# A change to a kernel

A Trainium2 kernel in raw Bass. Each change is traced through the code before it is run; then its result is given, and at the end why.

## The inputs

From the reference program:

~~~python
kernel_name = 'mk_cond_seq_d4_seqx_r4_a05c5b'
~~~

The reference program's inputs, by name, type and shape:

~~~text
x: float32 [4, 512, 512]
cond_2048: float32 [4, 512]
pos_BxS: int32 [4, 512]
mask_1x1xSxS_ff0: float32 [1, 1, 512, 512]
L0_cond_W_ada: float32 [1024, 512]
L0_cond_b_ada: float32 [1024]
L0_cond_Wq: float32 [512, 512]
L0_cond_Wkd: float32 [128, 512]
L0_cond_Wku: float32 [128, 128]
L0_cond_Wvu: float32 [128, 128]
L0_cond_Wo: float32 [512, 512]
L1_cond_ln1_w: float32 [512]
L1_cond_ln1_tw: float32 [512, 512]
L1_cond_ln2_w: float32 [512]
L1_cond_ln2_tw: float32 [512, 512]
L1_cond_Wq: float32 [512, 512]
L1_cond_Wk: float32 [64, 512]
L1_cond_Wv: float32 [64, 512]
L1_cond_Wo: float32 [512, 512]
L1_cond_Wg: float32 [2048, 512]
L1_cond_Wu: float32 [2048, 512]
L1_cond_Wd: float32 [512, 2048]
L2_cond_Wqkv: float32 [1536, 512]
L2_cond_q_bias: float32 [512]
L2_cond_v_bias: float32 [512]
L2_cond_scale_mul_log: float32 [1, 16, 1, 1]
L2_cond_Wproj: float32 [512, 512]
L2_cond_bproj: float32 [512]
L2_cond_Wada: float32 [3072, 512]
L2_cond_bada: float32 [3072]
L2_cond_Wfc1: float32 [2048, 512]
L2_cond_bfc1: float32 [2048]
L2_cond_Wfc2: float32 [512, 2048]
L2_cond_bfc2: float32 [512]
L3_cond_W1: float32 [8, 64, 256]
L3_cond_b1: float32 [8, 256]
L3_cond_W2: float32 [8, 256, 64]
L3_cond_b2: float32 [8, 64]
L3_cond_emb_W: float32 [512, 1024]
L3_cond_emb_b: float32 [1024]
L3_cond_ln_g: float32 [512]
L3_cond_ln_b: float32 [512]
L3_cond_out_W: float32 [512, 512]
L3_cond_out_b: float32 [512]
~~~

## The kernel

This version passes the check below. Parts that the changes do not touch are left out, as marked.

~~~python
from contextlib import ExitStack
from dataclasses import dataclass
import numpy as np
import concourse.bass as bass
from concourse import mybir
F32 = mybir.dt.float32
F32R = mybir.dt.float32r
I32 = mybir.dt.int32
ALU = mybir.AluOpType
ACT = mybir.ActivationFunctionType
AX_X = mybir.AxisListType.X
P = 128
B, T, D = 4, 512, 512
C = D // P
# ... lines 15 to 20 left out
NAMES = ("pe", "act", "dve", "pool")
class Step:
    n = {}
    def pe(self, k, e, b, at): pass
    def act(self, k, e, b, at): pass
    def dve(self, k, e, b, at): pass
    def pool(self, k, e, b, at): pass
def start_wait(k, e, at, *names, but={}):
    for name in names:
# ... lines 30 to 48 stand in the diff
        inc(e.tensor_scalar(ang, kk, k.freq[:, 0:1], None, ALU.mult))
        for src, parts, out in ((ang, (s.C1, s.C2, s.C3), k.work[:, 4, :]), (r, (s.C1, s.C2), k.work[:, 5, :])):
            inc(e.tensor_scalar(kk, src, 1 / (2 * np.pi), s.MAGIC, ALU.mult, ALU.add))
            inc(e.tensor_scalar(kk, kk, s.MAGIC, None, ALU.subtract))
# ... lines 53 to 76 stand in the diff
        s.i = {}
        for stage, b, name, kind, index in seq:
            s.orders[name].append((stage, b, kind, index))
            s.i[(stage.name, b, kind, index)] = (name, len(s.orders[name]))
        s.n = {n: len(order) for n, order in s.orders.items()}
    def waiter(s, k, at):
        past = dict.fromkeys(NAMES, 0)
        def after(name, b, kind, index):
            who, n = s.i[(name, b, kind, index)]
            if n <= past[who]:
                return []
            past[who] = n
            return [(k.done[who], at[who] + n)]
        return after
    def pe(s, k, e, b, at):
        start_wait(k, e, at, "act", "dve", "pool")
        after = s.waiter(k, at)
        for stage, batch, kind, index in s.orders["pe"]:
            stage.pe(k, e, batch, kind, index, after)
    def act(s, k, e, b, at):
        start_wait(k, e, at, "act", "dve", "pe", "pool")
        after = s.waiter(k, at)
        for stage, batch, kind, index in s.orders["act"]:
            stage.act(k, e, batch, kind, index, after)
    def dve(s, k, e, b, at):
        start_wait(k, e, at, "act", "dve", "pe", "pool")
        after = s.waiter(k, at)
        for stage, batch, kind, index in s.orders["dve"]:
            stage.dve(k, e, batch, kind, index, after)
    def pool(s, k, e, b, at):
        start_wait(k, e, at, "act", "dve", "pe", "pool")
        after = s.waiter(k, at)
# ... lines 109 to 116 stand in the diff
        squares = [("act", "square", c) for c in range(C)]
        scales = [("dve", "scale", c) for c in range(C)]
# ... lines 119 to 128 left out
    def reader(s, kind, index):
        return ("centre", C - 1) if kind == "mean" else ("log", 0)
    def pe(s, k, e, b, kind, i, after):
        bank = s.tab.claim(e, s, b, kind, i, after)
        for due in after(s.name, b, "xsum" if kind == "mean" else "vsum", 2):
            e.wait_ge(*due)
# ... lines 135 to 140 stand in the diff
                        e.wait_ge(*due)
# ... lines 142 to 155 left out
    def act(s, k, e, b, kind, c, after):
# ... lines 157 to 176 left out
        elif kind == "inverse":
            for due in after(s.name, b, "log", 0):
                e.wait_ge(*due)
            ins = e.activation(k.rstd, k.sd, ACT.Exp, scale=-0.5)
# ... lines 181 to 186 stand in the diff
                e.wait_ge(*due)
# ... lines 188 to 191 left out
    def dve(s, k, e, b, kind, c, after):
# ... lines 193 to 203 left out
        else:
            for due in after(s.name, b, "inverse", 0):
                e.wait_ge(*due)
            if s.rms:
                for key in s.h_free(b):
                    for due in after(*key):
# ... lines 210 to 215 stand in the diff
                                         op0=ALU.mult, op1=ALU.mult)
# ... lines 217 to 224 left out
class SideLinear:
    def __init__(s, name, groups):
        s.name, s.groups = name, groups
    def beats(s, b):
        return [[("pe", "mm", g), (group.by, "put", g)] for g, group in enumerate(s.groups)]
    def reader(s, kind, g):
        return ("put", g)
    def pe(s, k, e, b, kind, g, after):
        group = s.groups[g]
        bank = s.tab.claim(e, s, b, kind, g, after)
        if group.load and b == 0:
            e.wait_ge(*group.load)
        for columns, lhsT, rhs, start, stop, needs in group.mats(b):
            for key in needs:
                for due in after(*key):
                    e.wait_ge(*due)
            mm = e.matmul(bank[:, columns], lhsT, rhs, start=start, stop=stop)
        mm.then_inc(k.done["pe"], 1)
    def put_waits(s, e, b, g, after):
        for due in after(s.name, b, "mm", g):
            e.wait_ge(*due)
        for key in s.groups[g].free(b) if s.groups[g].free else ():
            for due in after(*key):
                e.wait_ge(*due)
    def act(s, k, e, b, kind, g, after):
        s.put_waits(e, b, g, after)
        s.groups[g].put(e, b, s.tab.at[(s.name, b, "mm", g)]).then_inc(k.done["act"], 1)
    def dve(s, k, e, b, kind, g, after):
# ... lines 253 to 259 stand in the diff
                for g in range(len(s.tiles(b)))]
    def reader(s, kind, g):
        return ("sin", g)
    def pe(s, k, e, b, kind, g, after):
# ... lines 264 to 269 stand in the diff
            e.wait_ge(*due)
# ... lines 271 to 286 stand in the diff
                e.wait_ge(*due)
# ... lines 288 to 291 left out
class SideQK:
    def __init__(s, name, z, ready):
        s.name, s.z, s.ready = name, z, ready
    def beats(s, b):
        tiles = [(w, c) for c in range(C) for w in range(2)]
# ... lines 297 to 300 left out
    def reader(s, kind, index):
        return ("guard", 0) if kind == "sum" else ("scale", index)
# ... lines 303 to 340 left out
            ins = e.tensor_scalar(k.sd, s.tab.at[(s.name, b, "sum", 1)], 1e-24, None, ALU.max)
# ... lines 342 to 352 left out
    def __init__(s, name, up, down, hide, y, b1, b2, loaded, x_ready, hide_free, y_free):
        s.name, s.up, s.down, s.hide, s.y, s.b1, s.b2 = name, up, down, hide, y, b1, b2
        s.loaded, s.x_ready, s.hide_free, s.y_free = loaded, x_ready, hide_free, y_free
# ... lines 356 to 364 left out
    def reader(s, kind, index):
        return ("gelu", index) if kind == "up" else ("put", index)
# ... lines 367 to 370 left out
        bank = s.tab.claim(e, s, b, kind, index, after)
# ... lines 372 to 408 left out
    def dve(s, k, e, b, kind, index, after):
        for due in after(s.name, b, "down", index):
            e.wait_ge(*due)
        for key in s.y_free(b):
            for due in after(*key):
                e.wait_ge(*due)
        e.tensor_scalar(s.y(b, index), s.tab.at[(s.name, b, "down", index)], s.b2[:, index:index + 1], None, ALU.add)\
            .then_inc(k.done["dve"], 1)
# ... lines 417 to 422 left out
        s.prob_fresh, s.turned_fresh = prob_fresh, turned_fresh
        s.k_loaded, s.biased = k_loaded, bias_loaded is not None
# ... lines 425 to 439 left out
        c, _, i, hl = s.units[u]
# ... lines 441 to 490 left out
    def reader(s, kind, u):
        return {"scores": (s.released, u), "turn": ("copy", u), "spread": ("divide", u), "values": ("out", u // 2)}[kind]
    def copy_waits(s, e, k, b, u, after):
        for due in after(s.name, b, "turn", u):
# ... lines 495 to 500 left out
        for key in s.turned_fresh if b == 0 else ():
# ... lines 502 to 504 left out
        _, ip, i, hl = s.units[u]
# ... lines 506 to 515 left out
        for key in s.prob_fresh if b == 0 else ():
# ... lines 517 to 571 left out
    tab.at, tab.before, read_by, sums, turns, sides = {}, {}, {}, {}, 0, 0
    for ops, side_banks in segments:
        for stage, b, name, kind, index in ops:
# ... lines 575 to 597 left out
    def claim(e, stage, b, kind, index, after):
        key = (stage.name, b, kind, index)
        if key in tab.before:
            for due in after(*tab.before[key]):
                e.wait_ge(*due)
        return tab.at[key]
    tab.claim = claim
    return Woven([op for ops, _ in segments for op in ops])
def fold(parts, *streams):
    behind = {}
    for first, last, beats in streams:
        for i, ops in enumerate(beats):
            behind.setdefault(first + (2 * i + 1) * (last - first) // (2 * len(beats)), []).extend(ops)
    return [op for i, ops in enumerate(parts) for op in ops + behind.get(i, [])]
def weave(tab, mains, sides, opening=(), closing=()):
# ... lines 613 to 623 left out
    for m, count in enumerate(per):
# ... lines 625 to 627 left out
    seen = [0] * (len(mains) + 1)
# ... lines 629 to 636 left out
    def turn(t, i):
        for h, b, u in units(t)[i:i + 1]:
            seq.append((h, b, "pe", "turn", u))
# ... lines 640 to 681 left out
    def __init__(s, name, h, high, low, ready, free):
        s.name, s.h, s.high, s.low, s.ready, s.free = name, h, high, low, ready, free
    def beats(s, b):
        return [[("act", "high", c), ("dve", "low", c)] for c in range(C)]
    def act(s, k, e, b, kind, c, after):
        for due in after(*s.ready(b, c)):
            e.wait_ge(*due)
        for key in s.free(b):
            for due in after(*key):
                e.wait_ge(*due)
        e.activation(s.high(b, c), s.h(b, c), ACT.Copy).then_inc(k.done["act"], 1)
    def dve(s, k, e, b, kind, c, after):
        for due in after(s.name, b, "high", c):
            e.wait_ge(*due)
        for key in s.free(b):
            for due in after(*key):
                e.wait_ge(*due)
        e.tensor_tensor(s.low(b, c), s.h(b, c), s.high(b, c).bitcast(F32), ALU.subtract).then_inc(k.done["dve"], 1)
# ... lines 700 to 702 left out
        s.name, s.gated, s.W, s.pieces, s.staged, s.loaded = name, gated, W, pieces, staged, loaded
# ... lines 704 to 708 left out
        s.steps = [(0, 0), (0, 1), (1, 0), (1, 1), (0, 2), (0, 3), (1, 2), (1, 3)] + \
# ... lines 710 to 736 left out
    def bank(s, kind, index):
        return s.ups * index[1] + index[2] if kind == "up" else 4 + index[1] % 2
    def reader(s, kind, index):
        if kind == "up":
            return ("gate" if s.gated and index[2] else "act", index[:2])
        return ("add", index)
    def pe(s, k, e, b, kind, index, after):
        bank = s.tab.claim(e, s, b, kind, index, after)
# ... lines 745 to 769 left out
        for key in [(s.name, b, "down", (st - 2, C - 1))] if st >= 2 else s.hidden_free:
# ... lines 771 to 793 left out
        if kind in ("high", "low"):
# ... lines 795 to 839 left out
def conditioned_stack(nc, a, out):
    ctx = ExitStack()
    with ctx:
        def sb(name, shape, dt=F32):
            return ctx.enter_context(nc.sbuf_tensor("sb_" + name, shape, dt))
        def sem(name):
            return ctx.enter_context(nc.semaphore(name))
        k = Kit()
        psum = ctx.enter_context(nc.psum_tensor("banks", [P, 8, 512], F32))
        k.bank = lambda i: psum[:, i, :]
        x = sb("x", [P, C, B, T])
        k.hN = sb("hN", [P, C, T])
# ... lines 852 to 854 left out
        k.ident = sb("ident", [P, P])
        k.ones = sb("ones", [P, P])
        k.strip = sb("strip", [P, 2, 32])
        k.freq = sb("freq", [P, 1])
        k.nmax = sb("nmax", [P, 2, 64])
# ... lines 860 to 866 stand in the diff
        cols = sb("cols", [P, 80])
        eps5 = sb("eps5", [P, 1])
        eps6 = sb("eps6", [P, 1])
        comb = sb("comb", [P, 6, C, B])
        def place(name, offset, shape, dt=F32):
            with ExitStack() as scope:
                if offset:
                    scope.enter_context(nc.sbuf_tensor(f"sb_{name}_offset", [P, offset], F32))
                return scope.enter_context(nc.sbuf_tensor("sb_" + name, shape, dt))
        W = place("W", 0, [P, 8192])
        k.bias = place("bias", 8192, [P, TT, T])
        k.Pr = place("Pr", 10240, [P, 6, T])
        k.R = place("R", 13312, [P, 2, 2, C, T])
        A = place("A", 21504, [P, 2, C, T])
        PT = place("PT", 30464, [P, 2, 4, TT, 2 * P])
        k.cosr = place("cos", 25600, [P, T])
        k.sinr = place("sin", 26112, [P, T])
        k.table = place("table", 26624, [P, 3, T])
# ... lines 885 to 891 stand in the diff
        pair_at = ((13312, 15360), (8192, 21504), (23552, 30464), (32512, 6144))
# ... lines 893 to 896 left out
        tiles = place("tiles", 37632, [P, 2, T])
# ... lines 898 to 910 left out
        low = lambda b, c: HL[b][:, c, :]
# ... lines 912 to 918 stand in the diff
        k.l_pos = sem("l_pos")
        l_vb = sem("l_vb")
        l_cs = sem("l_cs")
        l_wq1 = sem("l_wq1")
        l_k = sem("l_k")
        l_qk2, l_v2, l_wo2 = sem("l_qk2"), sem("l_v2"), sem("l_wo2")
        l_m = [sem(f"l_m{i}") for i in range(2)]
        s_zero = sem("s_zero")
        s_out = sem("s_out")
# ... lines 928 to 931 left out
        hN = lambda b, c: k.hN[:, c, :]
# ... lines 933 to 935 left out
        COLS = [("L1_cond_ln1_w", 4), ("L1_cond_ln2_w", 4), ("L2_cond_q_bias", 4), ("L2_cond_bproj", 4),
                ("L2_cond_bfc1", 16), ("L2_cond_bfc2", 4), ("L3_cond_b1", 16), ("L3_cond_b2", 4),
                ("L3_cond_ln_g", 4), ("L3_cond_ln_b", 4), ("L3_cond_out_b", 4)]
        col, o = {}, 0
# ... lines 940 to 942 left out
        MODB = [("L0_cond_b_ada", 0, 8), ("L2_cond_bada", 16, 24), ("L3_cond_emb_b", 40, 8)]
        def view(w, base, width, n=C):
            return w[:, base:base + n * width].rearrange("p (c m) -> p c m", c=n)
        wq0, wkd, wo0 = view(W, 0, D), view(W, 2048, P), view(W, 2560, D)
# ... lines 947 to 949 left out
        wv2 = [view(W, 2048, D, 2), view(W, 5120, D, 2)]
# ... lines 951 to 1032 stand in the diff
            return [(full, w[:, c, g * P:(g + 1) * P], src(c), c == 0, c == C - 1, needs(c)) for c in range(C)]
        def act_copy(dst, scale=1.0, bias=None):
# ... lines 1035 to 1044 left out
        LAST = 4 * NCH - 1
# ... lines 1046 to 1081 left out
        def post(n, w, gamma=None, free=None, load=None):
# ... lines 1083 to 1092 stand in the diff
                  free=lambda b: [("norm0", b, "var", 0)], load=load0)] + [
# ... lines 1094 to 1098 left out
            Group(lambda b: [(full, wku, latent, True, True, [("proj0", b, "put", 0)])], "act",
# ... lines 1100 to 1114 stand in the diff
                  free=qk_free("heads1"), load=(l_w[1], 48))] + [
            Group(lambda b, g=g: product(wq1, g, hsrc, scaled("norm1", b)), "act",
                  act_copy(lambda b, g=g: rq(b, g), 0.125), free=qk_free("heads1"), load=(l_wq1, 16)) for g in range(C)] + [
            Group(lambda b: [(slice(j * 64, (j + 1) * 64), k.hN[:, c, j * P:(j + 1) * P], wv1[:, c, :], c == 0, c == C - 1,
                              [("norm1", b, "scale", c)]) for j in range(TT) for c in range(C)], "dve",
# ... lines 1120 to 1126 stand in the diff
        post1 = post(1, wo1)
# ... lines 1128 to 1133 left out
        def among(*parts):
            placed = [((2 * i + 1) / (2 * len(part)), n, ops) for n, part in enumerate(parts)
                      for i, ops in enumerate(part)]
            return [ops for _, _, ops in sorted(placed, key=lambda entry: entry[:2])]
# ... lines 1138 to 1144 stand in the diff
            sides01.append(([] if m else pre(1, 0)) + pre(m + 1, 1) + among(late, pre(m + 1, 2), pre(m + 2, 0)) + [[]])
        def mlp_norm(n, A, Bias, before_h, before_t, spare=(), **more):
# ... lines 1147 to 1212 left out
        def among3(step):
# ... lines 1214 to 1220 stand in the diff
                l_m_at[layer].append(seen[n % 2])
# ... lines 1222 to 1226 left out
        def mlp(n, gated, W, staged, pieces, norm, pair, before, hbias=None, gamma=None):
# ... lines 1228 to 1242 left out
        tab = Kit()
        tab.units, tab.groups, tab.group_number = [], [], {}
# ... lines 1245 to 1247 left out
        attention01 = weave(tab, [(heads0, b) for b in range(B)] + [(heads1, b) for b in range(B)], sides01,
                            closing=[[], first[0], [], first[1], first[2], first[3]])
        qk = beats((qk2, 0))
        hidden1 = fold(parts[:start[LAST + 1]], (0, 3, beats((post1, 3))), (2, 3, mlp1.split(1)),
# ... lines 1252 to 1258 left out
        attention2 = weave(tab, [(heads2, b) for b in range(B)], sides2, opening=qk[7:],
                           closing=[[], first[0], [], first[1]])
        hidden2 = fold(parts, (0, 2, beats((pair2, 1))), (0, 4, beats((post2, 3))), (2, 3, mlp2.split(1)),
# ... lines 1262 to 1280 stand in the diff
                    continue
# ... lines 1282 to 1291 left out
                    body(0)
# ... lines 1293 to 1319 stand in the diff
                for c in range(C):
                    if c == C - 1:
                        e.wait_ge(l_k, 16 * (15 * b + 12))
                    for strip in range(4 if c < C - 1 else 3):
                        e.dma_start(k.R[32 * strip:32 * strip + 32, b % 2, 1, c, :], heads[32 * c:32 * c + 32, :])\
# ... lines 1325 to 1331 stand in the diff
                for q in range(4):
                    lanes, batch = slice(32 * q, 32 * q + 32), slice(32 * b, 32 * b + 32)
                    e.dma_start(k.cosr[lanes, :], k.table[batch, 0, :]).then_inc(l_cs, 16)
                    e.dma_start(k.sinr[lanes, :], k.table[batch, 1 if q % 2 else 2, :]).then_inc(l_cs, 16)
                if b == 0:
                    e.dma_start(wq1, rows("L1_cond_Wq")).then_inc(l_wq1, 16)
            for j in range(NCH):
# ... lines 1339 to 1343 left out
                for w, name in enumerate(("L1_cond_Wg", "L1_cond_Wu")):
                    e.dma_start(wup[:, :, w, :], rows(name)[:, :, j * HC:(j + 1) * HC]).then_inc(l_m[0], 16)
                if j:
                    done("mlp1", 0, "low", 2 * j - 1)
                e.dma_start(staged1[1][:].rearrange("p (t m) -> p t m", t=2),
                            rows("L1_cond_Wd")[:, 2 * j:2 * j + 2, :]).then_inc(l_m[1], 16)
# ... lines 1350 to 1355 left out
            e.dma_start(wq2, wqkv[:, :, 0:D]).then_inc(l_qk2, 16)
# ... lines 1357 to 1361 left out
            e.dma_start(k.bias[:], a["mask"].rearrange("(i p) t -> p i t", p=P)).then_inc(l_bias[1], 16)
            done(*mlp_up("mlp1", ended[3])[0])
            e.dma_start(wo2, rows("L2_cond_Wproj")).then_inc(l_wo2, 16)
            for j in range(NCH):
# ... lines 1366 to 1371 left out
                e.dma_start(staged2[j % 2][:, 0:C * HC].rearrange("p (c m) -> p c m", c=C),
                            rows("L2_cond_Wfc1")[:, :, j * HC:(j + 1) * HC]).then_inc(l_m[j % 2], 16)
                e.dma_start(staged2[j % 2][:, C * HC:C * HC + 2 * D].rearrange("p (t m) -> p t m", t=2),
                            rows("L2_cond_Wfc2")[:, 2 * j:2 * j + 2, :]).then_inc(l_m[j % 2], 16)
                if j == 3:
# ... lines 1377 to 1382 left out
                    e.dma_start(wout3[:], rows("L3_cond_out_W")).then_inc(l_w3, 16)
            for b in range(B):
                done("out3", b, "put", C - 1)
                e.dma_start(out[:, :, b, :], x[:, :, b, :]).then_inc(s_out, 16)
# ... lines 1387 to 1433 stand in the diff
    column = lambda v: np.ascontiguousarray(v.reshape(-1, P).T)
# ... lines 1435 to 1451 left out
def _constants():
    f = np.float32
    eye = np.eye(P, dtype=f)
# ... lines 1455 to 1457 left out
    for w in range(2):
# ... lines 1459 to 1464 stand in the diff
    f32 = (1.0 / f(10000.0) ** (np.arange(0, 32, 2, dtype=f) / f(32))).astype(f)
# ... lines 1466 to 1486 left out
~~~

## The check

Each version is built for the chip and then run in the instruction-level simulator with its race detector on. The run must end, and the outputs must be finite and agree with the reference within bounds. A version can fail by a data race, a semaphore race, a deadlock, NaN or inf, wrong values, a read of memory that it has not written, or a refusal by the build. The simulator fills memory that was never written with NaN and refuses most reads of bytes that still belong to an earlier tile.

## Change 1, to the kernel above

~~~diff
--- before.py
+++ after.py
@@ -30,19 +30,24 @@
         n = at[name] - but.get(name, 0)
         if n > 0:
             e.wait_ge(k.done[name], n)
-class Angles(Step):
-    n = {"dve": 15, "act": 2}
+class Angles:
     C1 = 6.28125
     C2 = float(np.float32(2 * np.pi - 6.28125))
     C3 = float(2 * np.pi - 6.28125 - float(np.float32(2 * np.pi - 6.28125)))
     MAGIC = 12582912.0
     TOP = 3.1415925
-    def dve(s, k, e, b, at):
-        done = [0]
+    name = "angles"
+    def dve(s, k, e, b, kind, index, after):
+        if kind == "negate":
+            for due in after(s.name, b, "sin", 0):
+                e.wait_ge(*due)
+            e.tensor_scalar(k.table[:, 2, :], k.table[:, 1, :], -1.0, None, ALU.mult).then_inc(k.done["dve"], 1)
+            return
+        steps = [0]
         def inc(ins):
-            done[0] += 1
-            ins.then_inc(k.done["dve"], 1)
-            e.wait_ge(k.done["dve"], at["dve"] + done[0])
+            steps[0] += 1
+            ins.then_inc(k.s_angle, 1)
+            e.wait_ge(k.s_angle, steps[0])
         e.wait_ge(k.l_pos, 16 * (B + 1))
         ang, kk, r = (k.work[:, i, :] for i in range(3))
         inc(e.tensor_copy(kk, k.pos))
@@ -53,24 +58,81 @@
             for part in parts:
                 inc(e.scalar_tensor_tensor(out=r, in0=kk, scalar=-part, in1=src, op0=ALU.mult, op1=ALU.add))
                 src = r
-            inc(e.tensor_scalar(out, r, s.TOP, -s.TOP, ALU.min, ALU.max))
             if len(parts) == 3:
+                inc(e.tensor_scalar(out, r, s.TOP, -s.TOP, ALU.min, ALU.max))
                 inc(e.tensor_scalar(r, r, float(np.pi / 2), None, ALU.add))
-        e.wait_ge(k.done["act"], at["act"] + 1)
-        inc(e.tensor_scalar(k.table[:, 2, :], k.table[:, 1, :], -1.0, None, ALU.mult))
-        assert done[0] == s.n["dve"], done
-    def act(s, k, e, b, at):
-        e.wait_ge(k.done["dve"], at["dve"] + s.n["dve"] - 1)
-        e.activation(k.table[:, 1, :], k.work[:, 4, :], ACT.Sin).then_inc(k.done["act"], 1)
-        e.activation(k.table[:, 0, :], k.work[:, 5, :], ACT.Sin).then_inc(k.done["act"], 1)
-class Ordered(Step):
-    def number(s, orders):
-        s.orders = orders
-        s.i = {op: (name, n + 1) for name, order in orders.items() for n, op in enumerate(order)}
-        s.n = {name: len(order) for name, order in orders.items()}
-    def wait(s, k, e, at, kind, index):
-        name, n = s.i[(kind, index)]
-        e.wait_ge(k.done[name], at[name] + n)
+        e.tensor_scalar(out, r, s.TOP, -s.TOP, ALU.min, ALU.max).then_inc(k.done["dve"], 1)
+    def act(s, k, e, b, kind, index, after):
+        for due in after(s.name, b, "reduce", 0):
+            e.wait_ge(*due)
+        src, out = (k.work[:, 4, :], k.table[:, 1, :]) if kind == "sin" else (k.work[:, 5, :], k.table[:, 0, :])
+        e.activation(out, src, ACT.Sin).then_inc(k.done["act"], 1)
+class Ada:
+    name = "ada"
+    def __init__(s, cond, w, loaded, rows, sel, mod, modb, plus, combs, first_loaded, cols_loaded, cond_loaded):
+        s.cond, s.w, s.loaded, s.rows, s.sel, s.mod, s.modb = cond, w, loaded, rows, sel, mod, modb
+        s.plus, s.combs = plus, combs
+        s.first_loaded, s.cols_loaded, s.cond_loaded = first_loaded, cols_loaded, cond_loaded
+    def block(s, j):
+        return [(s, 0, "pe", "block", j), (s, 0, "act", "row", j)]
+    def turn(s, j):
+        return [(s, 0, "pe", "turn", j), (s, 0, "dve", "mod", j)]
+    def reader(s, kind, j):
+        return ("row" if kind == "block" else "mod", j)
+    def pe(s, k, e, b, kind, j, after):
+        bank = s.tab.claim(e, s, b, kind, j, after)
+        if kind == "block":
+            if j == 0:
+                e.wait_ge(*s.first_loaded)
+                e.wait_ge(*s.cond_loaded)
+            if j == 4:
+                for due in after(s.name, b, "silu", 0):
+                    e.wait_ge(*due)
+            e.wait_ge(*s.loaded(j))
+            for c in range(C):
+                mm = e.matmul(bank[32 * c:32 * c + 32, :], s.cond[:, int(j >= 4), c, :], s.w(j)[:, c, :],
+                              start=True, stop=True)
+        else:
+            for due in after(s.name, b, "row", j):
+                e.wait_ge(*due)
+            for t in range(4):
+                mm = e.matmul(bank[:, B * t:B * t + B], s.rows[:, j % 2, t * P:(t + 1) * P], s.sel, start=True, stop=True)
+        mm.then_inc(k.done["pe"], 1)
+    def act(s, k, e, b, kind, j, after):
+        if kind == "silu":
+            e.wait_ge(*s.cond_loaded)
+            ins = e.activation(s.cond[:, 1, :, 0:B], s.cond[:, 0, :, 0:B], ACT.Silu)
+        elif kind == "row":
+            for due in after(s.name, b, "block", j):
+                e.wait_ge(*due)
+            if j >= 2:
+                for due in after(s.name, b, "turn", j - 2):
+                    e.wait_ge(*due)
+            ins = e.activation(s.rows[:, j % 2, :], s.tab.at[(s.name, b, "block", j)], ACT.Copy)
+        else:
+            e.wait_ge(*s.cols_loaded)
+            ins = e.activation(k.smul[:], k.smul[:], ACT.Exp)
+        ins.then_inc(k.done["act"], 1)
+    def dve(s, k, e, b, kind, j, after):
+        if kind == "mod":
+            for due in after(s.name, b, "turn", j):
+                e.wait_ge(*due)
+            if j == 0:
+                e.wait_ge(*s.first_loaded)
+            tiles = slice(4 * j, 4 * j + 4)
+            bank = s.tab.at[(s.name, b, "turn", j)][:, 0:4 * B].rearrange("p (t b) -> p t b", b=B)
+            ins = e.scalar_tensor_tensor(out=s.mod[:, tiles, :], in0=bank, scalar=s.plus[j],
+                                         in1=s.modb[:, tiles].unsqueeze(2).to_broadcast([P, 4, B]),
+                                         op0=ALU.add, op1=ALU.add)
+        else:
+            out, x, y, op, needs = s.combs[j]
+            if j == 0:
+                e.wait_ge(*s.cols_loaded)
+            for key in needs:
+                for due in after(s.name, b, *key):
+                    e.wait_ge(*due)
+            ins = e.tensor_tensor(out, x, y, op)
+        ins.then_inc(k.done["dve"], 1)
 class Woven(Step):
     def __init__(s, seq):
         s.orders = {n: [] for n in NAMES}
@@ -109,8 +171,10 @@
         for stage, batch, kind, index in s.orders["pool"]:
             stage.pool(k, e, batch, kind, index, after)
 class SideNorm:
-    def __init__(s, name, x, h, A, Bias, eps, x_ready, h_free, t_free, rms=False, extra=None, func=None, root=False):
-        s.h, s.func, s.root = h, func or ACT.Identity, root
+    def __init__(s, name, x, h, A, Bias, eps, x_ready, h_free, t_free, rms=False, extra=None, func=None, root=False,
+                 mod_ready=(), x_loaded=None):
+        s.x_loaded = x_loaded
+        s.h, s.func, s.root, s.mod_ready = h, func or ACT.Identity, root, mod_ready
         s.name, s.x, s.A, s.Bias, s.eps, s.rms, s.extra = name, x, A, Bias, eps, rms, extra
         s.x_ready, s.h_free, s.t_free = x_ready, h_free, t_free
     def beats(s, b):
@@ -135,6 +199,8 @@
         e.matmul(bank, k.ones[:], k.t1[:, 0, :], start=True, stop=True).then_inc(k.done["pe"], 1)
     def pool(s, k, e, b, kind, i, after):
         if kind == "xsum" and i < 2:
+            if s.x_loaded and i == 0:
+                e.wait_ge(*s.x_loaded(b))
             for c in (2 * i, 2 * i + 1):
                 for key in s.x_ready(b, c):
                     for due in after(*key):
@@ -181,6 +247,9 @@
         elif kind == "shift":
             for due in after(s.name, b, "scale", c):
                 e.wait_ge(*due)
+            for key in s.mod_ready:
+                for due in after(*key):
+                    e.wait_ge(*due)
             ins = e.activation(s.h(b, c), s.h(b, c), s.func, bias=s.Bias(b, c), scale=1.0)
         else:
             for due in after(s.name, b, "xsum", 1):
@@ -210,6 +279,9 @@
                         e.wait_ge(*due)
             else:
                 for due in after(s.name, b, "square", c):
+                    e.wait_ge(*due)
+            for key in s.mod_ready:
+                for due in after(*key):
                     e.wait_ge(*due)
             src = s.x(b, c) if s.rms else s.h(b, c)
             ins = e.scalar_tensor_tensor(out=s.h(b, c), in0=src, scalar=s.A(b, c), in1=k.rstd,
@@ -253,7 +325,7 @@
         s.put_waits(e, b, g, after)
         s.groups[g].put(e, b, s.tab.at[(s.name, b, "mm", g)]).then_inc(k.done["dve"], 1)
 class SideRope:
-    def __init__(s, name, tiles, ready, perm, tmp_free, loaded=None):
+    def __init__(s, name, tiles, ready, perm, tmp_free, loaded):
         s.name, s.tiles, s.ready, s.perm, s.tmp_free, s.loaded = name, tiles, ready, perm, tmp_free, loaded
     def beats(s, b):
         return [[("pe", "perm", g), ("dve", "sin", g), ("pool", "cos", g), ("pool", "add", g)]
@@ -264,6 +336,8 @@
         bank = s.tab.claim(e, s, b, kind, g, after)
         for due in after(*s.ready(b, g)):
             e.wait_ge(*due)
+        if g == 0 and b == 0:
+            e.wait_ge(*s.loaded(b))
         e.matmul(bank, s.perm, s.tiles(b)[g], start=True, stop=True).then_inc(k.done["pe"], 1)
     def dve(s, k, e, b, kind, g, after):
         for due in after(s.name, b, "perm", g):
@@ -271,16 +345,16 @@
         for key in [(s.name, b, "add", g - 2)] if g >= 2 else s.tmp_free(b):
             for due in after(*key):
                 e.wait_ge(*due)
-        if s.loaded and g == 0:
-            e.wait_ge(s.loaded, 16 * 8 * (b + 1))
+        if g == 0:
+            e.wait_ge(*s.loaded(b))
         e.tensor_tensor(k.ropet[:, g % 2, :], s.tab.at[(s.name, b, "perm", g)], k.sinr[:], ALU.mult).then_inc(k.done["dve"], 1)
     def pool(s, k, e, b, kind, g, after):
         z = s.tiles(b)[g]
         if kind == "cos":
             for due in after(s.name, b, "perm", g):
                 e.wait_ge(*due)
-            if s.loaded and g == 0:
-                e.wait_ge(s.loaded, 16 * 8 * (b + 1))
+            if g == 0:
+                e.wait_ge(*s.loaded(b))
             ins = e.tensor_tensor(z, z, k.cosr[:], ALU.mult)
         else:
             for due in after(s.name, b, "sin", g):
@@ -860,7 +934,6 @@
         k.sums = sb("sums", [P, 2, 64])
         k.rsum = sb("rsum", [P, 2, 64])
         k.smul = sb("smul", [P, C])
-        cond = sb("cond", [P, 2, C, B])
         ADA = 48
         mod = sb("mod", [P, ADA, B])
         modb = sb("modb", [P, ADA])
@@ -885,7 +958,10 @@
         k.ropet = place("ropet", 28160, [P, 2, T])
         perm = place("perm", 29184, [P, 2, P])
         V01 = place("V01", 29440, [P, 2, T])
-        k.WM = place("WM", 30464, [P, 2, 2048])
+        wada = [place(f"wada{i}", 30464 + 2048 * i, [P, C, D]) for i in range(3)]
+        ada_rows = place("ada_rows", 36608, [P, 2, D])
+        cond = place("cond", 37632, [P, 2, C, 32])
+        sel = place("sel", 37888, [P, B])
         V2 = [place(f"V2{i}", o, [P, TT, D]) for i, o in enumerate((25600, 28416))]
         vbias = place("vbias", 27648, [P, T])
         k.spread = place("spread", 28160, [P, 2, P])
@@ -912,7 +988,10 @@
         k.work = A[:, :, :, :].rearrange("p v c t -> p (v c) t")
         k.pos = k.work[:, 6, :].bitcast(I32)
         k.done = {n: sem(n + "_done") for n in NAMES}
-        l_x, l_const, l_cond = sem("l_x"), sem("l_const"), sem("l_cond")
+        l_x = [sem(f"l_x{b}") for b in range(B)]
+        l_first, l_rope, l_cols, l_cond = sem("l_first"), sem("l_rope"), sem("l_cols"), sem("l_cond")
+        l_ada = [sem(f"l_ada{i}") for i in range(3)]
+        k.s_angle = sem("s_angle")
         l_w = [sem(f"l_w{i}") for i in range(2)]
         l_w3 = sem("l_w3")
         l_bias = [sem(f"l_bias{i}") for i in range(2)]
@@ -951,82 +1030,21 @@
         def rows(name):
             return a[name].rearrange("(c p) m -> p c m", p=P)
         hsrc = lambda c: k.hN[:, c, :]
-        ADA_BLOCKS = ADA * P // D
-        class Ada(Ordered):
-            def __init__(s):
-                pe, act = [], [("silu", 0)]
-                for j in range(ADA_BLOCKS + 1):
-                    if j < ADA_BLOCKS:
-                        pe.append(("block", j))
-                        act.append(("row", j))
-                    if j >= 1:
-                        pe.append(("turn", j - 1))
-                act.append(("scales", 0))
-                s.number({"pe": pe, "act": act, "dve": [("eps", 0), ("eps", 1)]})
-            def pe(s, k, e, b, at):
-                e.wait_ge(l_cond, 16)
-                for kind, j in s.orders["pe"]:
-                    if kind == "block":
-                        if j == 4:
-                            s.wait(k, e, at, "silu", 0)
-                        if j >= 2:
-                            s.wait(k, e, at, "row", j - 2)
-                        e.wait_ge(l_m[j % 2], 16 * (j // 2 + 1))
-                        w = k.WM[:, j % 2, 0:C * D].rearrange("p (c m) -> p c m", c=C)
-                        for c in range(C):
-                            mm = e.matmul(k.bank(1 + j % 2)[0:B, :], cond[:, int(j >= 4), c, :], w[:, c, :],
-                                          start=c == 0, stop=c == C - 1)
-                    else:
-                        if j == 0:
-                            e.wait_ge(l_const, 16 * n_const)
-                        s.wait(k, e, at, "row", j)
-                        for t in range(4):
-                            mm = e.transpose(k.bank(0)[:, B * (4 * j + t):B * (4 * j + t + 1)],
-                                             k.hN[0:B, j % C, t * P:(t + 1) * P], k.ident[0:B, 0:B])
-                    mm.then_inc(k.done["pe"], 1)
-            def act(s, k, e, b, at):
-                e.wait_ge(l_cond, 16)
-                for kind, j in s.orders["act"]:
-                    if kind == "silu":
-                        ins = e.activation(cond[:, 1, :, :], cond[:, 0, :, :], ACT.Silu)
-                    elif kind == "row":
-                        s.wait(k, e, at, "block", j)
-                        if j >= C:
-                            s.wait(k, e, at, "turn", j - C)
-                        ins = e.activation(k.hN[0:B, j % C, :], k.bank(1 + j % 2)[0:B, :], ACT.Copy)
-                    else:
-                        e.wait_ge(l_const, 16 * n_const)
-                        ins = e.activation(k.smul[:], k.smul[:], ACT.Exp)
-                    ins.then_inc(k.done["act"], 1)
-            def dve(s, k, e, b, at):
-                e.memset(eps5[:], 1e-5).then_inc(k.done["dve"], 1)
-                e.memset(eps6[:], 1e-6).then_inc(k.done["dve"], 1)
-        ada = Ada()
-        class Mods(Step):
-            n = {"dve": 13}
-            def dve(s, k, e, b, at):
-                done = [0]
-                def inc(ins):
-                    done[0] += 1
-                    ins.then_inc(k.done["dve"], 1)
-                    e.wait_ge(k.done["dve"], at["dve"] + done[0])
-                def wide(ap):
-                    return ap.unsqueeze(2).to_broadcast([P, C, B])
-                start_wait(k, e, at, "pe", "dve", "act")
-                e.wait_ge(l_const, 16 * n_const)
-                inc(e.tensor_copy(mod[:].rearrange("p t b -> p (t b)"), k.bank(0)[:, 0:ADA * B]))
-                inc(e.tensor_tensor(mod[:], mod[:], modb[:].unsqueeze(2).to_broadcast([P, ADA, B]), ALU.add))
-                for t0, n in ((0, 4), (8, 8), (24, 8), (40, 4)):
-                    m = mod[:, t0:t0 + n, :]
-                    inc(e.tensor_scalar(m, m, 1.0, None, ALU.add))
-                inc(e.tensor_tensor(comb[:, 0], mod[:, 8:12, :], wide(col["L1_cond_ln1_w"]), ALU.mult))
-                inc(e.tensor_tensor(comb[:, 1], mod[:, 12:16, :], wide(col["L1_cond_ln2_w"]), ALU.mult))
-                inc(e.tensor_tensor(comb[:, 2], mod[:, 20:24, :], wide(col["L2_cond_bfc2"]), ALU.mult))
-                inc(e.tensor_tensor(comb[:, 5], mod[:, 16:20, :], wide(col["L2_cond_bproj"]), ALU.mult))
-                inc(e.tensor_tensor(comb[:, 3], mod[:, 40:44, :], wide(col["L3_cond_ln_g"]), ALU.mult))
-                inc(e.tensor_tensor(comb[:, 4], mod[:, 40:44, :], wide(col["L3_cond_ln_b"]), ALU.mult))
-                inc(e.tensor_tensor(comb[:, 4], comb[:, 4], mod[:, 44:48, :], ALU.add))
-                assert done[0] == s.n["dve"], done
+        def wide(name):
+            return col[name].unsqueeze(2).to_broadcast([P, C, B])
+        combs = [(comb[:, 0], mod[:, 8:12, :], wide("L1_cond_ln1_w"), ALU.mult, [("mod", 2)]),
+                 (comb[:, 1], mod[:, 12:16, :], wide("L1_cond_ln2_w"), ALU.mult, [("mod", 3)]),
+                 (comb[:, 2], mod[:, 20:24, :], wide("L2_cond_bfc2"), ALU.mult, [("mod", 5)]),
+                 (comb[:, 5], mod[:, 16:20, :], wide("L2_cond_bproj"), ALU.mult, [("mod", 4)]),
+                 (comb[:, 3], mod[:, 40:44, :], wide("L3_cond_ln_g"), ALU.mult, [("mod", 10)]),
+                 (comb[:, 4], mod[:, 40:44, :], wide("L3_cond_ln_b"), ALU.mult, [("mod", 10)]),
+                 (comb[:, 4], comb[:, 4], mod[:, 44:48, :], ALU.add, [("comb", 5), ("mod", 11)])]
+        n_cols = len(COLS) + 2
+        BLOCKS = ADA * P // D
+        ada = Ada(cond, lambda j: wada[j % 3], lambda j: (l_ada[j % 3], 16 * (j // 3 + 1)), ada_rows, sel[:], mod, modb,
+                  [float(j in (0, 2, 3, 6, 7, 10)) for j in range(BLOCKS)], combs, (l_first, 16 * 6),
+                  (l_cols, 16 * n_cols), (l_cond, 16))
+        angles = Angles()
         full, inv_root = slice(0, T), float(1 / np.sqrt(np.float32(32)))
         latent = k.t1[:, 3, :]
         def product(w, g, src, needs):
@@ -1083,10 +1101,11 @@
             return SideLinear(f"post{n}", [
                 Group(lambda b, g=g: product(w, g, lambda c: attended(b, c), divided(f"heads{n}", b)), "dve",
                       residual_put(g, gamma), load=load, free=free and (lambda b, g=g: free(b, g))) for g in range(C)])
-        load0 = (l_w[0], 80)
+        load0 = (l_w[0], 64)
         norm0 = SideNorm("norm0", k.xs, hN, modc(0), modc(4), eps5[:, 0:1], lambda b, c: [],
                          lambda b: [("proj0", b - 1, "mm", 5)] if b else [],
-                         lambda b: [("proj0", b - 1, "mm", 6)] if b else [])
+                         lambda b: [("proj0", b - 1, "mm", 6)] if b else [],
+                         mod_ready=[("ada", 0, "mod", 0), ("ada", 0, "mod", 1)], x_loaded=lambda b: (l_x[b], 16))
         v0 = lambda b: V01[:, b % 2, :]
         proj0 = SideLinear("proj0", [
             Group(lambda b: product(wkd, 0, hsrc, shifted("norm0", b)), "act", act_copy(lambda b: latent),
@@ -1100,15 +1119,16 @@
                   act_copy(lambda b: rk(b, C - 1)), free=qk_free("heads0"))])
         rope0 = SideRope("rope0", lambda b: [rk(b, C - 1)] + [rq(b, c) for c in range(C)],
                          lambda b, g: ("proj0", b, "put", g or 6), perm[:, 0, :],
-                         lambda b: [("rope0", b - 1, "add", 4)] if b else [])
+                         lambda b: [("rope0", b - 1, "add", 4)] if b else [], loaded=lambda b: (l_rope, 16 * 3))
         heads0 = Heads("heads0", 16, PT, rq, rk, lambda b, j, h: v0(b)[:, j * P + 32 * h:j * P + 32 * h + 32], attended,
                        lambda c, hl: c, l_bias[0], lambda i: i + 1, lambda b, c: ("rope0", b, "add", 1 + c),
                        lambda b, c: ("rope0", b, "add", 0), lambda b: ("proj0", b, "put", 5), out_free("heads0"),
-                       k_loaded=lambda b: (l_k, 16 * 15 * (b + 1)))
-        post0 = post(0, wo0)
+                       k_loaded=lambda b: (l_k, 16 * 15 * (b + 1)), turned_fresh=[("ada", 0, "turn", BLOCKS - 1)])
+        post0 = post(0, wo0, load=(l_w[0], 80))
         norm1 = SideNorm("norm1", k.xs, hN, combc(0), None, eps6[:, 0:1], lambda b, c: [("post0", b, "put", c)],
                          lambda b: [("proj1", b - 1, "mm", 5) if b else ("proj0", B - 1, "mm", 5)],
-                         lambda b: [("norm1", b - 1, "inverse", 0)] if b else [("proj0", B - 1, "mm", 6)], rms=True)
+                         lambda b: [("norm1", b - 1, "inverse", 0)] if b else [("proj0", B - 1, "mm", 6)], rms=True,
+                         mod_ready=[("ada", 0, "comb", len(combs) - 1)])
         v1 = lambda b: V01[:, b % 2, 0:TT * 64]
         proj1 = SideLinear("proj1", [
             Group(lambda b: product(wk1, 0, hsrc, scaled("norm1", b)), "act", act_copy(lambda b: rk(b, 0)),
@@ -1120,7 +1140,7 @@
                   lambda e, b, bank: e.tensor_copy(v1(b), bank[:, 0:TT * 64]), free=v_free("heads1"))])
         rope1 = SideRope("rope1", lambda b: [rk(b, 0)] + [rq(b, c) for c in range(C)],
                          lambda b, g: ("proj1", b, "put", g), perm[:, 1, :],
-                         lambda b: [("rope1", b - 1, "add", 4) if b else ("rope0", B - 1, "add", 4)], loaded=l_cs)
+                         lambda b: [("rope1", b - 1, "add", 4) if b else ("rope0", B - 1, "add", 4)], loaded=lambda b: (l_cs, 16 * 8 * (b + 1)))
         heads1 = Heads("heads1", 8, PT, rq, lambda b, c: rk(b, 0), lambda b, j, h: v1(b)[:, j * 64:(j + 1) * 64], attended,
                        lambda c, hl: 0, None, lambda i: TT, lambda b, c: ("rope1", b, "add", 1 + c),
                        lambda b, c: ("rope1", b, "add", 0), lambda b: ("proj1", b, "put", 5), out_free("heads1"))
@@ -1138,7 +1158,13 @@
         def pre(m, *which):
             stages, b = pres[m] if m < 2 * B else ((), 0)
             return beats(*[(stages[i], b) for i in which if stages])
-        lead = sum(pre(0, 0, 1, 2), [])
+        start = pre(0, 0, 1, 2)
+        blocks = [ada.block(0), ada.block(1) + ada.turn(0), ada.turn(1)] + \
+            [ada.block(j) + (ada.turn(j - 1) if j > 2 else []) for j in range(2, BLOCKS)] + [ada.turn(BLOCKS - 1)]
+        lead = [(ada, 0, "act", "silu", 0), (angles, 0, "dve", "reduce", 0), (angles, 0, "act", "sin", 0),
+                (angles, 0, "act", "cos", 0), (angles, 0, "dve", "negate", 0)] + start[0] + sum(blocks[:3], []) + \
+            fold(start[1:], (0, len(start) - 1, blocks[3:])) + [(ada, 0, "act", "scales", 0)] + \
+            [(ada, 0, "dve", "comb", i) for i in range(len(combs))]
         sides01 = []
         for m in range(2 * B - 1):
             late = beats(posts[m - 1]) if m else []
@@ -1214,7 +1240,7 @@
             parts = [beats((stage, step - late)) if 0 <= step - late < B else []
                      for late, stage in enumerate((experts, norm3, out3))]
             return sum(among(*parts), [])
-        l_m_at, seen = {1: [], 2: []}, [16 * 6, 16 * 6]
+        l_m_at, seen = {1: [], 2: []}, [0, 0]
         for layer, loads in ((1, [2, 1] * NCH), (2, [2] * NCH)):
             for n, m in enumerate(loads):
                 seen[n % 2] += 16 * m
@@ -1262,19 +1288,17 @@
                        (start[1], start[3], beats((norm2b, 2), (pair2, 2))),
                        (start[3], start[5], beats((norm2b, 3), (pair2, 3))))
         last3 = sum([among3(step) for step in range(B + 2)], [])
-        whole = seated(k, tab, [(lead, (7, 6, 5, 4)), (attention01, (7,)), (hidden1, (7, 6)), (attention2, (7,)),
+        whole = seated(k, tab, [(lead, (7, 6, 5, 4, 3, 2, 1, 0)), (attention01, (7,)), (hidden1, (7, 6)), (attention2, (7,)),
                                 (hidden2, (7, 6, 3, 2)), (last3, range(8))])
-        phases = [([ada, Angles(), Mods()], False), ([whole], False)]
+        phases = [([whole], False)]
         starts, total = [], dict.fromkeys(NAMES, 0)
         for stages, looped in phases:
             starts.append(dict(total))
             for n in NAMES:
                 total[n] += (B if looped else 1) * sum(st.n.get(n, 0) for st in stages)
         starts.append(dict(total))
-        L0P = 1
         PICK = {"pe": lambda st: st.pe, "act": lambda st: st.act, "dve": lambda st: st.dve,
                 "pool": lambda st: st.pool}
-        n_const = 6 + len(COLS) + len(MODB) + 1
         def engine(e, name, first, last):
             for (stages, looped), start in list(zip(phases, starts))[first:last]:
                 if not any(st.n.get(name, 0) or st.n == {} for st in stages):
@@ -1293,27 +1317,21 @@
         block = ctx.enter_context(nc.Block())
         @block.sync
         def _(e):
-            e.dma_start(cond[:, 0, :, :], a["condT"].rearrange("(c p) b -> p c b", p=P)).then_inc(l_cond, 16)
-            blocks = [("L0_cond_W_ada", 2), ("L1_cond_ln1_tw", 1), ("L1_cond_ln2_tw", 1), ("L2_cond_Wada", 6),
-                      ("L3_cond_emb_W", 2)]
-            n = 0
-            for name, count in blocks:
-                for j in range(count):
-                    if n >= 2:
-                        e.wait_ge(k.done["pe"], ada.i[("block", n - 2)][1])
-                    e.dma_start(k.WM[:, n % 2, 0:C * D].rearrange("p (c m) -> p c m", c=C),
-                                rows(name)[:, :, j * D:(j + 1) * D]).then_inc(l_m[n % 2], 16)
-                    n += 1
-                    if n == 1:
-                        for c in range(C):
-                            e.dma_start(x[:, c, :, :], a["x"][c * P:(c + 1) * P]).then_inc(l_x, 16)
-            def wait_phase(p):
-                for name in NAMES:
-                    if starts[p][name]:
-                        e.wait_ge(k.done[name], starts[p][name])
             def done(*key):
                 name, n = whole.i[key]
-                e.wait_ge(k.done[name], starts[L0P][name] + n)
+                e.wait_ge(k.done[name], n)
+            e.wait_ge(s_zero, 4)
+            e.dma_start(cond[:, 0, :, 0:B], a["condT"].rearrange("(c p) b -> p c b", p=P)).then_inc(l_cond, 16)
+            blocks = [(name, j) for name, count in
+                      (("L0_cond_W_ada", 2), ("L1_cond_ln1_tw", 1), ("L1_cond_ln2_tw", 1), ("L2_cond_Wada", 6),
+                       ("L3_cond_emb_W", 2)) for j in range(count)]
+            xrows = a["x"].rearrange("(c p) b t -> p c b t", p=P)
+            for n, (name, j) in enumerate(blocks):
+                if n >= 3:
+                    done("ada", 0, "block", n - 3)
+                e.dma_start(wada[n % 3][:], rows(name)[:, :, j * D:(j + 1) * D]).then_inc(l_ada[n % 3], 16)
+                for b in {0: (0,), 4: (1,), 8: (2, 3)}.get(n, ()):
+                    e.dma_start(x[:, :, b, :], xrows[:, :, b, :]).then_inc(l_x[b], 16)
             for b in range(B):
                 done("rope0", b, "add", 0)
                 heads = k.R[:, b % 2, 1, C - 1, :]
@@ -1325,7 +1343,7 @@
                             .then_inc(l_k, 16)
             for b in range(B):
                 if b == 0:
-                    wait_phase(L0P)
+                    done("angles", 0, "negate", 0)
                     done("rope0", B - 1, "add", 4)
                 else:
                     done("rope1", b - 1, "add", 4)
@@ -1387,47 +1405,45 @@
             e.wait_ge(s_out, 16 * B)
         @block.gpsimd
         def _(e):
-            e.dma_start(k.ident[:], a["ident"]).then_inc(l_const, 16)
-            e.dma_start(k.ones[:], a["ones"]).then_inc(l_const, 16)
-            e.dma_start(k.strip[:], a["strip"].rearrange("w p m -> p w m")).then_inc(l_const, 16)
-            e.dma_start(perm[:], a["perm"].rearrange("w p m -> p w m")).then_inc(l_const, 16)
-            e.dma_start(k.cosr[:], a["cos0"]).then_inc(l_const, 16)
-            e.dma_start(k.sinr[:], a["sin0"]).then_inc(l_const, 16)
             e.dma_start(k.freq[:], a["freq"]).then_inc(k.l_pos, 16)
             for b in range(B):
                 e.dma_start(k.pos[32 * b:32 * b + 32, :], a["pos"][b].partition_broadcast(32)).then_inc(k.l_pos, 16)
-            for name, _ in COLS:
-                e.dma_start(col[name], a[name]).then_inc(l_const, 16)
-            e.dma_start(k.smul[:], a["L2_cond_scale_mul_log"]).then_inc(l_const, 16)
-            e.memset(modb[:], 0.0).then_inc(s_zero, 1)
-            e.wait_ge(s_zero, 1)
+            e.dma_start(k.ident[:], a["ident"]).then_inc(l_first, 16)
+            e.dma_start(k.ones[:], a["ones"]).then_inc(l_first, 16)
+            e.dma_start(sel[:], a["sel"]).then_inc(l_first, 16)
+            e.wait_ge(s_zero, 4)
             for name, t0, n in MODB:
-                e.dma_start(modb[:, t0:t0 + n], a[name]).then_inc(l_const, 16)
-            e.dma_start(k.bias[:], a["mask0"].rearrange("(i p) t -> p i t", p=P)).then_inc(l_bias[0], 16)
-            for dst, name in ((wq0, "L0_cond_Wq"), (wkd, "L0_cond_Wkd"), (wo0, "L0_cond_Wo")):
-                e.dma_start(dst, rows(name)).then_inc(l_w[0], 16)
+                e.dma_start(modb[:, t0:t0 + n], a[name]).then_inc(l_first, 16)
+            e.dma_start(wkd, rows("L0_cond_Wkd")).then_inc(l_w[0], 16)
+            e.dma_start(wq0, rows("L0_cond_Wq")).then_inc(l_w[0], 16)
             e.dma_start(wku, a["L0_cond_Wku"]).then_inc(l_w[0], 16)
             e.dma_start(wvu, a["L0_cond_Wvu"]).then_inc(l_w[0], 16)
+            e.dma_start(perm[:], a["perm"].rearrange("w p m -> p w m")).then_inc(l_rope, 16)
+            e.dma_start(k.cosr[:], a["cos0"]).then_inc(l_rope, 16)
+            e.dma_start(k.sinr[:], a["sin0"]).then_inc(l_rope, 16)
+            e.dma_start(k.bias[:], a["mask0"].rearrange("(i p) t -> p i t", p=P)).then_inc(l_bias[0], 16)
+            for name, _ in COLS:
+                e.dma_start(col[name], a[name]).then_inc(l_cols, 16)
+            e.dma_start(k.smul[:], a["L2_cond_scale_mul_log"]).then_inc(l_cols, 16)
+            e.dma_start(k.strip[:], a["strip"].rearrange("w p m -> p w m")).then_inc(l_cols, 16)
+            e.dma_start(wo0, rows("L0_cond_Wo")).then_inc(l_w[0], 16)
             for dst, name in ((wk1, "L1_cond_Wk"), (wv1, "L1_cond_Wv"), (wo1, "L1_cond_Wo")):
                 e.dma_start(dst, rows(name)).then_inc(l_w[1], 16)
-            e.wait_ge(l_x, 16 * C)
             engine(e, "pool", 0, len(phases))
         @block.tensor
         def _(e):
-            engine(e, "pe", 0, 1)
-            e.wait_ge(l_x, 16 * C)
-            e.wait_ge(l_const, 16 * n_const)
-            engine(e, "pe", 1, len(phases))
+            engine(e, "pe", 0, len(phases))
         @block.vector
         def _(e):
-            engine(e, "dve", 0, 1)
-            e.wait_ge(l_x, 16 * C)
-            engine(e, "dve", 1, len(phases))
+            e.memset(eps5[:], 1e-5).then_inc(s_zero, 1)
+            e.memset(eps6[:], 1e-6).then_inc(s_zero, 1)
+            e.memset(cond[:], 0.0).then_inc(s_zero, 1)
+            e.memset(modb[:], 0.0).then_inc(s_zero, 1)
+            engine(e, "dve", 0, len(phases))
         @block.scalar
         def _(e):
-            engine(e, "act", 0, 1)
-            e.wait_ge(l_x, 16 * C)
-            engine(e, "act", 1, len(phases))
+            e.wait_ge(s_zero, 4)
+            engine(e, "act", 0, len(phases))
 def _layout(inputs):
     g = {n: np.asarray(v) for n, v in inputs.items()}
     T_ = lambda w: np.ascontiguousarray(w.T)
@@ -1459,6 +1475,7 @@
         o["strip"][w, :, 4 * w:4 * w + 4] = np.kron(np.eye(4), np.ones((32, 1)))
         for c in range(4):
             o["spread"][w, 32 * c + 4 * w:32 * c + 4 * w + 4] = np.kron(np.eye(4), np.ones((1, 32)))
+    o["sel"] = np.concatenate([np.eye(32, B, dtype=f)] * 4)
     o["perm"] = np.stack([np.kron(np.eye(P // d), np.roll(np.eye(d), d // 2, axis=0)).astype(f)
                           for d in (32, 64)])
     row = np.arange(P)
~~~

### Trace

1. Hunks in order.
 - Angles becomes a woven stage with its own semaphore `s_angle`; buffers `k.work`, `k.table`.
 - Ada becomes a woven stage using `cond`, `wada`, `ada_rows`, `sel`, `mod`, `modb`, `comb`.
 - SideNorm gains `mod_ready` and `x_loaded`.
 - SideRope takes `loaded` as a function, and PE waits on it too.
 - `cond` is moved and padded to 32 columns. `k.WM` is dropped for three `wada` slots at 30464, 32512 and 34560, `ada_rows` at 36608, and `sel` at 37888.
 - Semaphores: `l_x` per batch, plus `l_first`, `l_rope`, `l_cols` and `l_ada[3]`.
 - `load0` goes from `(l_w[0], 80)` to `(l_w[0], 64)`, and post0 takes `(l_w[0], 80)`.
 - heads0 gains `turned_fresh`.
 - `lead` now weaves in angles and ada, and may use all eight banks. `seen` starts at 0. There is one phase.
 - The sync and gpsimd DMA order is rewritten; vector does the memsets; the input `sel` is new.

2. Angles. Does the split counter keep one `done` increment per woven op? Each inner step increments `s_angle` and waits for `steps[0]`. The last `tensor_scalar(out, r, ...)`, after the loop, gives the only `k.done["dve"]` increment. For three parts, `work[4]` is clamped inside, then r is shifted by pi/2; for two parts, `work[5]` is the tail write. `sin` and `cos` wait on `reduce`, and `negate` waits on `sin`. `l_pos` has 5 DMAs and the wait is 16*(B+1)=80. Counts agree.

3. Ada arithmetic. Block j issues four matmuls with lhsT `cond[:, v, c, :]`, 128x32, into `bank[32*c:32*c+32, :]`. Each has start=True in its own quadrant, and the Trainium skill's PSUM page makes the zero region bank x quadrant, so none disturbs another. `rows` holds partial sums at partitions 32c+b. `sel` is four stacked eye(32, B), so `turn` sums c for each b into `bank[:, 4t:4t+4]`. The four turn matmuls clear bits of the bank, not data, and none accumulates. The values match the old chain plus transpose.

4. Plus and comb. The old +1 covered tiles 0-3, 8-15, 24-31 and 40-43, which are j = 0, 2, 3, 6, 7 and 10, the new list. Comb 6 needs `("comb", 5)` and `("mod", 11)`; both are listed. `mod` 0 and 1 sit in `blocks[:3]`, ahead of the folded norm0 beats, so `mod_ready` meets no later DVE op.

5. Unwritten bytes. Columns B..31 of `cond` are zeroed by vector. Sync waits `s_zero` 4 before its cond DMA, and act waits 4 before using eps. The unloaded 8:16 of `modb` is zeroed, and the MODB DMAs come after `s_zero` 4. `l_first` gets ident, ones, sel and three MODB entries: 6, waited as 96. `l_cols` gets 11+2=13, waited as 16*n_cols. `l_rope` gets 3, waited as 48. Each of these waits takes the full total.

6. wada ring. DMA n waits for block n-3, which itself waited `(l_ada[j%3], 16*(j//3+1))`. For n=3: slot 0, issued after block 0, and wait 32. For n=11: slot 2, after block 8, wait 64. At most one DMA is in flight per semaphore.

7. Overlays. `wada` spans 30464..36608, `ada_rows` to 37632, `cond` to 37888, `sel` to 37892. PT starts at 30464 and covers these. `turned_fresh=[("ada", 0, "turn", 11)]` makes the b==0 copy wait for the last turn, by which time blocks, rows and `sel` have been read on PE in order. `tiles` at 37632 overlaps `cond`; its users are in lines left out.

8. Removed phase waits. Does PE read `k.strip` without `l_const`? Its uses are in lines left out, but `scales` on act and `comb` 0 on DVE wait for `l_cols` before attention work on those engines, so work needing their results is ordered. `k.ones`: PE waits `l_first` in block 0; whether `start[0]` carries a PE op lies in left-out beats. x: pool waits `l_x[b]` at xsum 0. Rope: PE, DVE and pool wait on `loaded`.

9. `l_m` counts: the six early increments per semaphore went with the old Ada, and `seen` now starts at 0. These agree.

10. `l_w[0]`. gpsimd issues wkd, wq0, wku and wvu, each `.then_inc(l_w[0], 16)`: 64. Then come perm, cos0, sin0, mask0, the COLS, smul and strip, none followed by a wait, and then `e.dma_start(wo0, rows("L0_cond_Wo")).then_inc(l_w[0], 16)`, total 80. PE's proj0 waits `l_w[0] >= 64` for wkd, wq0, wku and wvu. Is the fifth increment held until that wait passes? gpsimd's only earlier wait is `s_zero` 4, and no wait stands between wvu and wo0. So five DMAs may be in flight on one semaphore with a threshold of 64.

11. Can wo0's increments count toward the 64? The Trainium skill's DMA page says a DMA's engines post their +1s independently, completion order on a queue is not a substitute for a wait, and two DMAs in flight sharing one semaphore can satisfy a threshold before the earlier one has landed. Here three of the first four plus wo0 give 64 with one weight still missing, for instance wvu. Before the change the wait was 80, the whole total, so no subset could meet it.

12. Do other partial waits show this form to be harmless? `l_k` at 16*(15b+12) is waited by the issuing queue itself before the last three go out, so nothing later is in flight. `l_cs` is gated by rope1 of the previous batch. `l_ada` is gated as in step 6. Only `l_w[0]` at 64 is ungated.

13. Weighing. Arithmetic, counts and overlays close on the printed lines. The open fault is the proj0 wait at 64, which wo0's increment can help meet, present on every schedule as a structure. A detector that orders same-queue DMA completions would let it through; one that follows the completion rule reports a wait met by different increments. The forecast is a semaphore race on `l_w[0]`.

Verdict before the run: it fails with a semaphore race (chance of passing: 36 in 100).

### Result

The version failed with a semaphore race.

~~~text
SemaphoreRace: PE (I-871) waits for semaphore $116 l_w0 >= 64, which can be met by Pool (I-301) (incremented it to 16), Pool (I-302) (incremented it to 32), Pool (I-303) (incremented it to 48), Pool (I-304) (incremented it to 64) and also by Pool (I-302) (incremented it to 32), Pool (I-303) (incremented it to 48), Pool (I-304) (incremented it to 64), Pool (I-322) (incremented it to 80): on hardware the wait may pass after either.
~~~

## Trying a fix

Steps 10 and 11 already found this: PE (I-871) waits `l_w0 >= 64`; Pool (I-301) to (I-304) are wkd, wq0, wku and wvu, and (I-322) is wo0's fifth increment. A semaphore of wo0's own removes that increment without stalling the Pool.

~~~diff
--- before.py
+++ after.py
@@ -995,4 +995,5 @@
         l_w = [sem(f"l_w{i}") for i in range(2)]
         l_w3 = sem("l_w3")
+        l_wo0 = sem("l_wo0")
         l_bias = [sem(f"l_bias{i}") for i in range(2)]
         k.l_pos = sem("l_pos")
@@ -1125,5 +1126,5 @@
                        lambda b, c: ("rope0", b, "add", 0), lambda b: ("proj0", b, "put", 5), out_free("heads0"),
                        k_loaded=lambda b: (l_k, 16 * 15 * (b + 1)), turned_fresh=[("ada", 0, "turn", BLOCKS - 1)])
-        post0 = post(0, wo0, load=(l_w[0], 80))
+        post0 = post(0, wo0, load=(l_wo0, 16))
         norm1 = SideNorm("norm1", k.xs, hN, combc(0), None, eps6[:, 0:1], lambda b, c: [("post0", b, "put", c)],
                          lambda b: [("proj1", b - 1, "mm", 5) if b else ("proj0", B - 1, "mm", 5)],
@@ -1427,5 +1428,5 @@
             e.dma_start(k.smul[:], a["L2_cond_scale_mul_log"]).then_inc(l_cols, 16)
             e.dma_start(k.strip[:], a["strip"].rearrange("w p m -> p w m")).then_inc(l_cols, 16)
-            e.dma_start(wo0, rows("L0_cond_Wo")).then_inc(l_w[0], 16)
+            e.dma_start(wo0, rows("L0_cond_Wo")).then_inc(l_wo0, 16)
             for dst, name in ((wk1, "L1_cond_Wk"), (wv1, "L1_cond_Wv"), (wo1, "L1_cond_Wo")):
                 e.dma_start(dst, rows(name)).then_inc(l_w[1], 16)
~~~

On the printed lines `l_w[0]` now ends at 64 with four DMAs, so proj0 needs all of them, and post0 needs the one DMA of `l_wo0`. The totals of `l_first`, `l_rope`, `l_cols` and `l_w[1]` equal their waits. The risks are one more semaphore, a left-out wait that still counts to 80 on `l_w[0]`, and a race on an overlay that the first message hid. A pass is more likely than not. Chance of passing: 77 in 100.

The patched version passed the check.

The run confirms that the race on `l_w[0]` is gone and that no other fault of the check follows; it was not a run on a chip. The patch cures the fault and adds no ordering between the loads. It costs one more semaphore and gives up no part of the change. A Pool wait for 64 on `l_w[0]` just before the `wo0` load would also order its increment.

## Why change 1 failed

Where a wait for at least a count counts DMA increments, an increment that it did not count is safe only when it is ordered after that wait or after the increments that the wait counted. The increment of `wo0` was ordered after neither. The Trainium skill's DMA page gives the reason: DMAs on one queue complete unordered, and two in flight on one semaphore can fill a threshold early. Before the change the wait for 80 was the full total of the same five loads, so no subset met it.

By that page a chip is exposed too: PE could read a projection weight before it landed. The late placing of `wo0` does not order its increment.

The trace in hindsight. The forecast before the run was right, and steps 10 and 11 decided it. Step 11's example leaves out `wvu`, while the message leaves out `wkd`; both are valid subsets. Step 7, on the users of `tiles`, and step 8, on `k.strip` and `k.ones`, rested on left-out lines. The patched version passes with those lines unchanged, which settles both doubts for the simulator's check only. Step 13 left open whether the detector takes same-queue completions as ordered; the message shows that it does not take these increments of `l_w[0]` as ordered for this wait.

To carry over. When a wait for at least a count covers only some of the DMA increments of a semaphore, check that every increment that it does not count is ordered after the wait or after the increments that it counts. Being on the same queue does not order completions.
